# Expert phase of a GNN + MoE kernel: four-deep gather and output buffers, four tiles per loop trip, the transposed-input copy moved from ScalarE to VectorE, and a tighter slot-tile count

A Trainium2 kernel in raw Bass, reviewed for correctness before it was run.

## The reference

~~~python
import numpy as np
import jax
import jax.numpy as jnp
def _softmax(x, axis=-1):
    return jax.nn.softmax(x, axis=axis)
def _gelu(x):
    return jax.nn.gelu(x, approximate=True)
def _silu(x):
    return jax.nn.silu(x)
def _sigmoid(x):
    return jax.nn.sigmoid(x)
def _layernorm(x, axis=-1, eps=1e-05):
    m = jnp.mean(x, axis=axis, keepdims=True)
    v = jnp.var(x, axis=axis, keepdims=True)
    return (x - m) / jnp.sqrt(v + eps)
def _scatter_add(tgt, idx, src, axis=0):
    return tgt.at[idx].add(src)
def _segment_sum(src, seg, n):
    return jax.ops.segment_sum(src, seg, n)
kernel_name = 'mk_gnn_ffn_d1_gnn_r8_1b2186'
def setup_inputs(seed: int=0):
    np.random.seed(seed)
    _w = jnp.asarray
    def _rec_inputs():
        import jax
        import jax.numpy as jnp
        _gk = jax.random.key(seed)
        x = -0.0002117 + 1 * jax.random.normal(jax.random.fold_in(_gk, 1), (6250, 256), jnp.float32)
        src = jax.random.randint(jax.random.fold_in(_gk, 2), (100000,), 0, 6250, jnp.int32)
        dst = jax.random.randint(jax.random.fold_in(_gk, 3), (100000,), 0, 6250, jnp.int32)
        _o = jnp.argsort(dst, stable=True)
        src = src[_o]
        dst = dst[_o]
        return (x, src, dst)
    x, src, dst = _rec_inputs()
    def _L0_gnn_setup():
        import jax, jax.numpy as jnp
        import numpy as np
        NEG = -1000.0
        SLOPE = 0.01
        N_NODES, N_EDGES, D_IN, D_OUT, N_HEADS = (12500, 200000, 256, 64, 4)
        key = jax.random.key(seed)
        k0, k1, k2, k3, k4 = jax.random.split(key, 5)
        h = jax.random.normal(k0, (N_NODES, D_IN), jnp.float32)
        src = jax.random.randint(k1, (N_EDGES,), 0, N_NODES)
        dst = jax.random.randint(k2, (N_EDGES,), 0, N_NODES)
        W = jax.random.normal(k3, (N_HEADS, D_IN, D_OUT), jnp.float32) / np.sqrt(D_IN)
        att = jax.random.normal(k4, (N_HEADS, 2 * D_OUT), jnp.float32) / np.sqrt(2.0 * D_OUT)
        return {'h': h, 'W': W, 'att': att, 'src': src, 'dst': dst}
    _L0_gnn_all = _L0_gnn_setup()
    _L0_gnn_in = {k: v for k, v in _L0_gnn_all.items() if k in ('W', 'att')}
    del _L0_gnn_all
    def _L0_ffn_setup():
        import jax, jax.numpy as jnp
        import numpy as np
        E = 8
        K = 2
        D = 256
        H = 512
        DOUT = 256
        EPS = 1e-05
        key = jax.random.key(seed)
        ks = jax.random.split(key, 9)
        s = 0.02
        return {'x': jax.random.normal(ks[0], (4, 1024, D), jnp.float32), 'gamma': 1.0 + 0.05 * jax.random.normal(ks[1], (D,), jnp.float32), 'beta': 0.05 * jax.random.normal(ks[2], (D,), jnp.float32), 'Wr': 0.01 * jax.random.normal(ks[3], (D, E), jnp.float32), 'br': jnp.zeros((E,), jnp.float32), 'W1': s * jax.random.normal(ks[4], (E, D, H), jnp.float32), 'b1': s * jax.random.normal(ks[5], (E, H), jnp.float32), 'W2': s * jax.random.normal(ks[6], (E, H, DOUT), jnp.float32), 'b2': s * jax.random.normal(ks[7], (E, DOUT), jnp.float32)}
    _L0_ffn_all = _L0_ffn_setup()
    _L0_ffn_in = {k: v for k, v in _L0_ffn_all.items() if k in ('gamma', 'beta', 'Wr', 'br', 'W1', 'b1', 'W2', 'b2')}
    del _L0_ffn_all
    return {'x': x, 'src': src, 'dst': dst, 'L0_gnn_W': _L0_gnn_in['W'], 'L0_gnn_att': _L0_gnn_in['att'], 'L0_ffn_gamma': _L0_ffn_in['gamma'], 'L0_ffn_beta': _L0_ffn_in['beta'], 'L0_ffn_Wr': _L0_ffn_in['Wr'], 'L0_ffn_br': _L0_ffn_in['br'], 'L0_ffn_W1': _L0_ffn_in['W1'], 'L0_ffn_b1': _L0_ffn_in['b1'], 'L0_ffn_W2': _L0_ffn_in['W2'], 'L0_ffn_b2': _L0_ffn_in['b2']}
def reference(x, src, dst, L0_gnn_W, L0_gnn_att, L0_ffn_gamma, L0_ffn_beta, L0_ffn_Wr, L0_ffn_br, L0_ffn_W1, L0_ffn_b1, L0_ffn_W2, L0_ffn_b2):
    import jax
    import jax.numpy as jnp
    def _L0_gnn_ref(h, W, att, src, dst):
        import jax, jax.numpy as jnp
        import numpy as np
        NEG = -1000.0
        SLOPE = 0.01
        N_NODES, N_EDGES, D_IN, D_OUT, N_HEADS = (12500, 200000, 256, 64, 4)
        N = h.shape[0]
        H, _, F = W.shape
        z = jnp.einsum('nd,hdf->nhf', h, W)
        a_src, a_dst = (att[:, :F], att[:, F:])
        es = jnp.einsum('nhf,hf->nh', z, a_src)
        ed = jnp.einsum('nhf,hf->nh', z, a_dst)
        e = jax.nn.leaky_relu(es[src] + ed[dst], SLOPE)
        e = jnp.where(e == 0.0, NEG, e)
        m = jax.ops.segment_max(e, dst, num_segments=N)
        m = jnp.where(jnp.isfinite(m), m, 0.0)
        ex = jnp.exp(e - m[dst])
        denom = jax.ops.segment_sum(ex, dst, num_segments=N)
        safe = jnp.where(denom[dst] > 0.0, denom[dst], 1.0)
        alpha = ex / safe
        out = jax.ops.segment_sum(alpha[:, :, None] * z[src], dst, num_segments=N)
        return out.reshape(N, H * F)
    def _L0_ffn_ref(x, gamma, beta, Wr, br, W1, b1, W2, b2):
        import jax, jax.numpy as jnp
        import numpy as np
        E = 8
        K = 2
        D = 256
        H = 512
        DOUT = 256
        EPS = 1e-05
        mu = jnp.mean(x, axis=-1, keepdims=True)
        var = jnp.mean(jnp.square(x - mu), axis=-1, keepdims=True)
        xn = (x - mu) * jax.lax.rsqrt(var + EPS) * gamma + beta
        logits = jnp.einsum('bsd,de->bse', xn, Wr) + br
        top_vals, top_idx = jax.lax.top_k(logits, K)
        w = jax.nn.softmax(top_vals, axis=-1)
        w_full = jnp.einsum('bsk,bske->bse', w, jax.nn.one_hot(top_idx, E, dtype=w.dtype))
        y = jnp.zeros(x.shape[:-1] + (DOUT,), x.dtype)
        for e in range(E):
            h = jax.nn.gelu(jnp.einsum('bsd,dh->bsh', xn, W1[e]) + b1[e], approximate=False)
            y_e = jnp.einsum('bsh,hd->bsd', h, W2[e]) + b2[e]
            y = y + y_e * w_full[..., e, None]
        return y
    x = x + _L0_gnn_ref(_layernorm(x, axis=-1), L0_gnn_W, L0_gnn_att, src, dst)
    x = x + _L0_ffn_ref(_layernorm(x, axis=-1)[None], L0_ffn_gamma, L0_ffn_beta, L0_ffn_Wr, L0_ffn_br, L0_ffn_W1, L0_ffn_b1, L0_ffn_W2, L0_ffn_b2)[0]
    return x
_drawn_inputs = setup_inputs
def setup_inputs(seed=0):
    import zlib
    import numpy as np
    out = dict(_drawn_inputs(seed))
    spreads = {'L0_ffn_br': (0.0, 0.1)}
    factors = {'L0_ffn_gamma': 6.339, 'L0_ffn_beta': 5.221, 'L0_ffn_b1': 8.0, 'L0_ffn_b2': 4.402}
    for name, (base, spread) in spreads.items():
        noise = np.random.default_rng([zlib.crc32(name.encode()), seed]).standard_normal(out[name].shape)
        drawn = base * np.exp(spread * noise) if base else spread * noise
        out[name] = jnp.asarray(drawn.astype(out[name].dtype))
    for name, factor in factors.items():
        out[name] = (out[name] * factor).astype(out[name].dtype)
    return out
~~~

## The kernel before

This version passed the check below.

Parts that the change does not touch are left out, as marked.

~~~python
from contextlib import ExitStack
import concourse.bass as bass
from concourse import mybir
P = 128
F32 = mybir.dt.float32
I32 = mybir.dt.int32
ALU = mybir.AluOpType
ACT = mybir.ActivationFunctionType
AX_X = mybir.AxisListType.X
DVE_ONLY = (mybir.EngineType.DVE,)
PE_ONLY = (mybir.EngineType.PE,)
WHY_IN_RANGE = "the table is clamped on the chip to the buffer's range"
N_NODES, N_EDGES = 6250, 100000
D = 256
HEADS, HD = 4, 64
HB = HD + 1
ROW = HEADS * HB + HEADS
E, TOPK, HID = 8, 2, 512
NT = -(-N_NODES // P) + 1
NP = NT * P
PAD_ROW = (NT - 1) * P
ET = -(-N_EDGES // P)
PAD_DST = 8191
SB = 32
NB = -(-(ET + NT - 2) // SB)
NB += NB % 2
STEPS = NB * SB
SJ = -(-(STEPS + 1) // P)
SP = SJ * P
ST_ = TOPK * N_NODES // P + E + 1
ST_ += ST_ % 2
SLOTS = ST_ * P
BIG = 1e30
EPS = 1e-5
SLOPE, NEG = 0.01, -1000.0
class Chain:
    def __init__(self, eng, sem, base=0):
        self.eng, self.sem, self.base, self.n = eng, sem, base, 0
    def __call__(self, ins):
        self.n += 1
        ins.then_inc(self.sem, 1)
        self.eng.wait_ge(self.sem, self.base + self.n)
class Mem:
    def __init__(self, nc, ctx):
        self.nc, self.ctx = nc, ctx
    def sb(self, name, shape, dt=F32):
        return self.ctx.enter_context(self.nc.sbuf_tensor(name, shape, dt))
    def ps(self, name, shape):
        return self.ctx.enter_context(self.nc.psum_tensor(name, shape, F32))
    def sem(self, name):
        return self.ctx.enter_context(self.nc.semaphore(name))
    def sems(self, name, n):
        return [self.sem(f"{name}{i}") for i in range(n)]
def constants_phase(nc, K):
# ... lines 55 to 70 left out
def step_table_phase(nc, K, dram, src, dst):
    CH = ET // 2
    with ExitStack() as ctx:
# ... lines 74 to 161 left out
        def _(dve):
# ... lines 163 to 171 left out
            link(v.tensor_tensor(row[0:1, 1, :], row[0:1, 0, :], row[0:1, 1, :], ALU.subtract))
            v.tensor_tensor(row[0:1, 1, :], row[0:1, 1, :], tiles[0:1, 0, :], ALU.subtract).then_inc(row_done, 1)
            dve.wait_ge(bc_done, 1)
            for a in range(2):
# ... lines 176 to 204 left out
def chain_table_phase(nc, K):
    with ExitStack() as ctx:
# ... lines 207 to 216 left out
        def _(dve):
# ... lines 218 to 225 left out
            link(v.tensor_scalar(K["first_node"][:], pf[:, 0:NB], K["iota_col"][:, 0:1], None, ALU.is_equal))
def mean_and_rstd(nc, dve, link, stats, mean, rstd, tmp, var_ready, std_ready, n):
    v = nc.vector
    half = stats.rearrange("p t (o c) -> p t o c", o=2)
# ... lines 230 to 240 left out
def node_phase(nc, K, dram, x, W, att):
    ZC = HEADS * HD
    CHUNKS = 5
    TC = NT // CHUNKS
    with ExitStack() as ctx:
# ... lines 246 to 279 left out
        def _(pe):
# ... lines 281 to 285 left out
            with pe.Fori(0, NT // 2) as i:
                for u in range(2):
                    pe.wait_ge(xn_done, i * 2 + (u + 1))
                    for k in range(2):
                        mm = nc.tensor.transpose(t_ps[:, u, k * P:(k + 1) * P], xn[:, u, k * P:(k + 1) * P],
                                                 K["ident"][:])
                    mm.then_inc(xt_done, 1)
                    pe.wait_ge(xt_copied, i * 2 + (u + 1))
                    pe.wait_ge(z_free, i * 2 + (u + 1))
# ... lines 295 to 298 left out
        @block.scalar
        def _(act):
            act.wait_ge(var_ready, 1)
            nc.scalar.activation(rstd[:], rstd[:], ACT.Sqrt, bias=K["eps"][:, 0:1]).then_inc(std_ready, 1)
            with act.Fori(0, NT // 2) as i:
                for u in range(2):
                    act.wait_ge(xt_done, i * 2 + (u + 1))
                    act.wait_ge(z_free, i * 2 + (u + 1))
                    nc.scalar.copy(xT[:, u].rearrange("p k n -> p (k n)"), t_ps[:, u, 0:2 * P]).then_inc(xt_copied, 1)
        @block.vector
        def _(dve):
# ... lines 310 to 331 left out
            def normalise(t, u, count):
                dve.wait_ge(xt_done, count) if count is not None else None
                v.tensor_scalar(xn[:, u], xr[:, bass.ds(t, 1), :].rearrange("p a c -> p (a c)"),
                                mean[:, bass.ds(t, 1)], rstd[:, bass.ds(t, 1)],
# ... lines 336 to 368 left out
def graph_tables(nc, ctx):
    m = Mem(nc, ctx)
    return {
        "step_node": m.sb("step_node", [1, STEPS + SB], I32),
        "loc_dst": m.sb("loc_dst", [P, SP]),
        "src_idx": m.sb("src_idx", [P, SP], I32),
        "reset_fwd": m.sb("reset_fwd", [P, NB, P]),
        "reset_bwd": m.sb("reset_bwd", [P, NB, P]),
        "whole": m.sb("whole", [P, 2, NB]),
        "goes_on": m.sb("goes_on", [1, NB]), "first_node": m.sb("first_node", [P, NB]),
        "ed": m.sb("ed", [P, NT, HEADS]),
    }
def expert_buffers(nc, ctx):
    m = Mem(nc, ctx)
    return {
        "w1": m.sb("w1_all", [P, 2, E * HID]), "w2": m.sb("w2_all", [P, 4, E * D]),
        "b1": m.sb("b1_all", [P, E * HID]), "b2": m.sb("b2_all", [P, E * D]), "weights_in": m.sem("weights_in"),
        "tile_expert": m.sb("tile_expert", [1, ST_ + 2], I32), "slot_w": m.sb("slot_w", [ST_ + 2, P]),
        "xn_now": m.sb("xn_now", [P, 2, D]),
    }
def edge_phase(nc, K, dram):
    G4 = SB // 4
    S8 = SB // 8
    HK = HEADS * (SB + 1)
    Y = 4
    with ExitStack() as ctx:
        m = Mem(nc, ctx)
        rows = m.sb("edge_rows", [P, 2, SB, ROW])
        onehot = m.sb("onehot", [P, 2, SB, P])
        onehot_t = m.sb("onehot_t", [P, 2, 4, P])
        idx = m.sb("edge_idx", [P, 2, SB], I32)
        sc, sc2 = m.sb("scores", [P, HEADS, SB]), m.sb("scores2", [P, HEADS, SB])
        fwd, bwd, top = m.sb("fwd", [P, P]), m.sb("bwd", [P, P]), m.sb("top", [P, P])
# ... lines 402 to 409 left out
        y = m.sb("weighted", [P, Y, HEADS * HB])
        t_ps, ed_ps, e_ps = m.ps("oh_ps", [P, 2, 512]), m.ps("ed_ps", [P, 512]), m.ps("e_ps", [P, 512])
        small, out_ps = m.ps("small_ps", [P, 512]), m.ps("out_ps", [P, 2, 512])
        gath, rows_free, idx_c = m.sems("gathered", 2), m.sem("rows_free"), m.sem("idx_copied")
        issuing = m.sem("edge_gathers_issuing")
        oh_built, oh_free, oht_ps, oht_sb, oht_free = (m.sem("oh_built"), m.sem("oh_free"), m.sem("oht_ps"),
# ... lines 416 to 429 left out
        def _(pool):
            pool.sem_inc(rows_free, 2)
            with pool.Fori(0, NB // 2) as i:
                for u in range(2):
                    pool.wait_ge(rows_free, i * 2 + (u + 1))
                    nc.gpsimd.tensor_copy(idx[:, u], K["src_idx"][:, bass.ds(i * (2 * SB) + u * SB, SB)]
                                          ).then_inc(idx_c, 1)
                    pool.wait_ge(idx_c, i * 2 + (u + 1))
                    pool.sem_inc(issuing, 1)
                    for k in range(SB):
                        nc.gpsimd.indirect_dma_start(
                            out=rows[:, u, k, :], out_offset=None, in_=dram["z_table"],
                            in_offset=bass.IndirectOffsetOnAxis(ap=idx[:, u, k:k + 1], axis=0)
                        ).then_inc(gath[u], 16)
        @block.tensor
        def _(pe):
# ... lines 446 to 507 left out
        @block.scalar
        def _(act):
            def copy_turned(b, groups):
                for g in groups:
                    act.wait_ge(oht_ps, b * G4 + (g + 1))
                    act.wait_ge(ed_done, b * G4 + (g - 1)) if not isinstance(b, int) else (
                        act.wait_ge(ed_done, g - 1) if g >= 2 else None)
                    nc.scalar.copy(onehot_t[:, g % 2].rearrange("p q n -> p (q n)"), t_ps[:, g % 2, :]
                                   ).then_inc(oht_sb, 1)
            copy_turned(0, range(G4))
            with act.Fori(0, NB // 2) as i:
                for u in range(2):
                    b = i * 2 + u
                    act.wait_ge(dl_ready, b + 1)
                    nc.scalar.activation(g4[:], dl4[:], ACT.Exp).then_inc(g_done, 1)
                    act.wait_ge(x_turned, b + 1)
                    nc.scalar.activation(wt[:, u].rearrange("p h k -> p (h k)"), e_ps[:, 0:P], ACT.Exp
                                         ).then_inc(w_done, 1)
                    copy_turned(b + 1, range(G4))
        @block.vector
        def _(dve):
            v = nc.vector
            PER = 26
# ... lines 531 to 541 left out
            with dve.Fori(0, NB // 2) as i:
                for u in range(2):
# ... lines 544 to 546 left out
                    dve.wait_ge(ed_done, b * G4 + G4)
                    dve.wait_ge(gath[u], i * (16 * SB) + 16 * SB)
                    es = rows[:, u, :, HEADS * HB:ROW].rearrange("p k h -> p h k")
                    link(v.tensor_tensor(sc2[:], ed_ps[:, 0:P].rearrange("p (k h) -> p h k", h=HEADS), es, ALU.add))
# ... lines 551 to 633 left out
def token_phase(nc, K, M, dram, x, gamma, beta, Wr, br, W1, b1, W2, b2, out):
    CHUNKS = 10
    TC = NT // CHUNKS
    NR = NT * E
    KT = TOPK * NT
    acc, table = K["acc"], dram["slot_table"]
    with ExitStack() as ctx:
        m = Mem(nc, ctx)
        xin = m.sb("x_chunk", [P, 2, TC, D])
        stats, mean, rstd, tmp = (m.sb("stats2", [P, NT, 6]), m.sb("mean2", [P, NT]), m.sb("rstd2", [P, NT]),
                                  m.sb("ln_tmp2", [P, NT]))
        den, den2 = m.sb("den", [P, NT, HEADS]), m.sb("den2", [P, NT, HEADS])
        att = m.sb("att_out", [P, 2, D])
        gam, bet, br_b = m.sb("gamma_b", [P, D]), m.sb("beta_b", [P, D]), m.sb("br_b", [P, E])
        wr = m.sb("wr", [P, 2, E])
        xT = m.sb("xT2", [P, 2, 2, P])
        lg, lg2 = m.sb("logits", [P, NT, E]), m.sb("logits2", [P, NT, E])
        iota_e, valid = m.sb("iota_expert", [P, E]), m.sb("valid", [P, NT])
        tok_f, tok_i = m.sb("token_f", [P, NT]), m.sb("token_i", [P, NT], I32)
        best, which = m.sb("best", [P, TOPK, NT]), m.sb("which", [P, TOPK, NT])
        oh, cand = m.sb("expert_oh", [P, TOPK, NT, E]), m.sb("cand", [P, NT, E])
        tot, inc, keep = m.sb("tot", [P, E, KT]), m.sb("inc", [P, E, KT]), m.sb("keep", [P, E, KT])
        jt, gt = m.sb("jt", [P, ST_]), m.sb("gt", [P, E, ST_])
        ntl, ctl, base = m.sb("ntiles", [P, E]), m.sb("cum_tiles", [P, E]), m.sb("slot_base", [P, E])
        rank = m.sb("rank", [P, TOPK, NT, E])
        pos, pos_i = m.sb("pos", [P, TOPK, NT]), m.sb("pos_i", [P, NT, TOPK], I32)
        wgt, pay = m.sb("wgt", [P, TOPK, NT]), m.sb("payload", [P, NT, TOPK, 2], I32)
        pay_now, pos_now = m.sb("pay_now", [P, 2, TOPK, 2], I32), m.sb("pos_now", [P, 2, TOPK], I32)
        before = m.sb("before", [P, P])
        blank = m.sb("blank_slots", [ST_ + 2, P, 2], I32)
        exp_f = m.sb("tile_expert_f", [1, ST_ + 2, E])
        jrow = m.sb("tile_row", [1, ST_ + 2])
        exp_s = m.sb("tile_expert_s", [1, ST_ + 2])
        t_ps, l_ps, r_ps = m.ps("t2_ps", [P, 2, 512]), m.ps("l_ps", [P, 2, 512]), m.ps("r_ps", [P, 4, 512])
        small_in, w_in, x_in, x_used = m.sem("small_in"), M["weights_in"], m.sems("x2_in", 2), m.sem("x_used")
        dch, x1_done, x1_out, made = m.sem("dve_t"), m.sem("x1_done"), m.sem("x1_out"), m.sem("made")
        st_done, var_ready, std_ready, ach = m.sem("st_done"), m.sem("var2"), m.sem("std2"), m.sem("att_ch")
        xn_out, xt_done, xt_cp = m.sems("xn2_out", 2), m.sem("xt2_done"), m.sem("xt2_cp")
        l_done, l_free, ex_in, ex_out = m.sem("l_done"), m.sem("l_free"), m.sem("ex_in"), m.sem("ex_out")
        oh_done, r_done, blank_out, pay_done = (m.sem("oh_done"), m.sem("r_done"), m.sem("blank_out"),
                                                m.sem("pay_done"))
        issuing = m.sem("slot_scatters_issuing")
        now_c, scat, gb, norm_c = m.sem("now_c"), m.sems("scattered", 2), m.sem("gb"), m.sem("norm_c")
        block = ctx.enter_context(nc.Block())
        def tile(t):
            return acc[:, bass.ds(t, 1), 0:D].rearrange("p a f -> p (a f)")
        @block.sync
        def _(sp):
# ... lines 682 to 684 left out
            for o, a in ((gam, gamma), (bet, beta), (br_b, br)):
                sp.dma_start(o[:], a.rearrange("(o d) -> o d", o=1).broadcast_to([P, a.shape[0]])
                             ).then_inc(small_in, 16)
            sp.dma_start(wr[:], Wr.rearrange("(k p) e -> p k e", p=P)).then_inc(small_in, 16)
            for c in range(2, CHUNKS):
                sp.wait_ge(x_used, (c - 1) * TC)
                sp.dma_start(xin[:, c % 2], x[c * TC * P:(c + 1) * TC * P, :].rearrange("(t p) d -> p t d", p=P)
                             ).then_inc(x_in[c % 2], 16)
            sp.wait_ge(made, 1)
            sp.dma_start(table[0:(ST_ + 2) * P, :].rearrange("(t p) c -> t (p c)", p=P),
                         blank[:].rearrange("t p c -> t (p c)")).then_inc(blank_out, 16)
            for c in range(CHUNKS):
                sp.wait_ge(x_used, (c + 1) * TC)
                sp.dma_start(out[c * TC * P:(c + 1) * TC * P, :].rearrange("(t p) d -> p t d", p=P),
                             acc[:, c * TC:(c + 1) * TC, 0:D]).then_inc(x1_out, 16)
            with sp.Fori(0, NT // 2) as i:
                for u in range(2):
                    sp.wait_ge(norm_c, i * 2 + (u + 1))
                    sp.dma_start(dram["xn"][bass.ds((i * 2 + u) * P, P), :], M["xn_now"][:, u]).then_inc(xn_out[u], 16)
# ... lines 704 to 708 left out
        def _(pool):
            g = nc.gpsimd
            link = Chain(pool, gb)
            kw = dict(allow_small_or_imprecise_dtypes=True)
            link(g.iota(blank[:, :, 0], pattern=[[1, P]], base=PAD_ROW, channel_multiplier=0))
            link(g.memset(blank[:, :, 1], 0))
            pool.sem_inc(made, 1)
            link(g.iota(iota_e[:], pattern=[[1, E]], base=0, channel_multiplier=0, **kw))
            link(g.iota(tok_f[:], pattern=[[P, NT]], base=0, channel_multiplier=1, **kw))
            link(g.iota(tok_i[:], pattern=[[P, NT]], base=0, channel_multiplier=1))
            link(g.iota(jt[:], pattern=[[P, ST_]], base=0, channel_multiplier=0, **kw))
            link(g.iota(jrow[:], pattern=[[1, ST_ + 2]], base=0, channel_multiplier=0, **kw))
            link(g.memset(keep[:], 1.0))
            link(g.memset(keep[:, :, 0:1], 0.0))
            link(g.affine_select(out=before[:], in_=K["ones"][:], compare_op=ALU.is_gt, fill=0.0, base=0,
                                 pattern=[[1, P]], channel_multiplier=-1))
            pool.sem_inc(made, 1)
            pool.wait_ge(pay_done, 1)
            pool.wait_ge(blank_out, 16)
            def scatter_pair(i):
                for u in range(2):
                    if not isinstance(i, int):
                        pool.wait_ge(scat[u], i * (16 * TOPK))
                    g.tensor_copy(pay_now[:, u].rearrange("p k c -> p (k c)"),
                                  pay[:, bass.ds(i * 2 + u, 1)].rearrange("p a k c -> p (a k c)")).then_inc(now_c, 1)
                    g.tensor_copy(pos_now[:, u], pos_i[:, bass.ds(i * 2 + u, 1)].rearrange("p a k -> p (a k)")
                                  ).then_inc(now_c, 1)
                    pool.wait_ge(now_c, i * 4 + (2 * u + 2))
                    pool.sem_inc(issuing, 1)
                    for k in range(TOPK):
                        g.indirect_dma_start(out=table, in_=pay_now[:, u, k, :], in_offset=None,
                                             out_offset=bass.IndirectOffsetOnAxis(ap=pos_now[:, u, k:k + 1], axis=0)
                                             ).then_inc(scat[u], 16)
            scatter_pair(0)
            with pool.Fori(1, NT // 2) as i:
                scatter_pair(i)
            for u in range(2):
                pool.wait_ge(scat[u], 16 * TOPK * (NT // 2))
        @block.tensor
        def _(pe):
            pe.wait_ge(small_in, 64)
            with pe.Fori(0, NT // 2) as i:
                for u in range(2):
                    pe.wait_ge(norm_c, i * 2 + (u + 1))
                    for k in range(2):
                        mm = nc.tensor.transpose(t_ps[:, u, k * P:(k + 1) * P], M["xn_now"][:, u, k * P:(k + 1) * P],
                                                 K["ident"][:])
                    mm.then_inc(xt_done, 1)
                    pe.wait_ge(xt_cp, i * 2 + (u + 1))
                    pe.wait_ge(l_free, i * 2 + (u + 1))
                    for k in range(2):
# ... lines 760 to 769 left out
        @block.scalar
        def _(act):
            for k in range(2):
                act.dma_start(M["w1"][:, k].rearrange("p (e h) -> p e h", e=E),
# ... lines 774 to 781 left out
            for n in range(2):
                act.wait_ge(var_ready, n + 1)
                nc.scalar.activation(rstd[:], rstd[:], ACT.Sqrt, bias=K["eps"][:, 0:1]).then_inc(std_ready, 1)
            with act.Fori(0, NT // 2) as i:
                for u in range(2):
                    act.wait_ge(xt_done, i * 2 + (u + 1))
                    act.wait_ge(l_free, i * 2 + (u + 1))
                    nc.scalar.copy(xT[:, u].rearrange("p k n -> p (k n)"), t_ps[:, u, 0:2 * P]).then_inc(xt_cp, 1)
            act.wait_ge(ex_in, 1)
            nc.scalar.activation(wgt[:, 1, :], wgt[:, 1, :], ACT.Exp).then_inc(ex_out, 1)
            act.wait_ge(w_in, 16 * 8)
        @block.vector
        def _(dve):
# ... lines 795 to 801 left out
            for c in range(CHUNKS):
                dve.wait_ge(x_in[c % 2], 16 * (c // 2 + 1))
                with dve.Fori(0, TC) as i:
                    t = i + c * TC
                    a = acc[:, bass.ds(t, 1), :].rearrange("p a (h f) -> p (a h) f", h=HEADS)
                    v.tensor_tensor(att[:, 0].rearrange("p (h f) -> p h f", h=HEADS), a[:, :, 0:HD],
                                    den[:, bass.ds(t, 1), :].rearrange("p a h -> p (a h)").unsqueeze(2)
                                    .broadcast_to([P, HEADS, HD]), ALU.mult).then_inc(ach, 1)
                    dve.wait_ge(ach, t + 1)
                    v.tensor_tensor(tile(t), att[:, 0], xin[:, c % 2, bass.ds(i, 1), :].rearrange("p a d -> p (a d)"),
# ... lines 812 to 850 left out
            for k in range(TOPK):
# ... lines 852 to 859 left out
                if k == 0:
                    link(v.tensor_scalar(cand[:], oh[:, 0], -BIG, None, ALU.mult))
                    link(v.tensor_tensor(lg2[:], lg[:], cand[:], ALU.add))
                link(v.tensor_tensor(oh[:, k], oh[:, k], valid[:].unsqueeze(2).broadcast_to([P, NT, E]), ALU.mult))
            dve.sem_inc(oh_done, 1)
            v.tensor_tensor(wgt[:, 1, :], best[:, 1, :], best[:, 0, :], ALU.subtract).then_inc(ex_in, 1)
            dve.wait_ge(ex_out, 1)
            link(v.tensor_scalar(wgt[:, 0, :], wgt[:, 1, :], 1.0, None, ALU.add))
            link(v.reciprocal(wgt[:, 0, :], wgt[:, 0, :]))
            link(v.tensor_tensor(wgt[:, 1, :], wgt[:, 1, :], wgt[:, 0, :], ALU.mult))
            dve.wait_ge(r_done, 1)
            for k in range(TOPK):
                link(v.tensor_copy(tot[:, :, k * NT:(k + 1) * NT],
                                   r_ps[:, 2 + k, 0:NR].rearrange("p (t e) -> p e t", e=E)))
            fl = "p e s -> p (e s)"
            link(v.tensor_tensor_scan(inc[:].rearrange(fl), keep[:].rearrange(fl), tot[:].rearrange(fl), 0.0,
                                      ALU.mult, ALU.add))
            link(v.tensor_tensor(gt[:], inc[:, :, KT - 1:KT].broadcast_to([P, E, ST_]),
                                 jt[:].unsqueeze(1).broadcast_to([P, E, ST_]), ALU.is_gt))
            link(v.tensor_reduce(ntl[:], gt[:], AX_X, ALU.add))
            link(v.tensor_tensor_scan(ctl[:], K["ones"][:, 0:E], ntl[:], 0.0, ALU.mult, ALU.add))
            link(v.tensor_tensor(base[:], ctl[:], ntl[:], ALU.subtract))
            link(v.tensor_scalar(base[:], base[:], float(P), None, ALU.mult))
            link(v.tensor_tensor(inc[:], inc[:], tot[:], ALU.subtract))
            link(v.tensor_tensor(inc[:], inc[:], base[:].unsqueeze(2).broadcast_to([P, E, KT]), ALU.add))
            for k in range(TOPK):
                link(v.tensor_tensor(rank[:, k], r_ps[:, k, 0:NR].rearrange("p (t e) -> p t e", e=E),
                                     inc[:, :, k * NT:(k + 1) * NT].rearrange("p e t -> p t e"), ALU.add))
            link(v.tensor_tensor(rank[:], rank[:], oh[:], ALU.mult))
            link(v.tensor_reduce(pos[:], rank[:], AX_X, ALU.add))
            link(v.tensor_scalar(tmp[:], valid[:], 0.0, None, ALU.is_equal))
            link(v.tensor_scalar(mean[:], tok_f[:], float((ST_ + 2) * P - (NT - 2) * P), None, ALU.add))
            link(v.tensor_tensor(mean[:], mean[:], tmp[:], ALU.mult))
            link(v.tensor_scalar(tmp[:], tmp[:], 2.0 * P, None, ALU.mult))
            for k in range(TOPK):
                if k:
                    link(v.tensor_tensor(mean[:], mean[:], tmp[:], ALU.add))
                link(v.tensor_tensor(pos_i[:, :, k], pos[:, k], mean[:], ALU.add))
                link(v.tensor_copy(pay[:, :, k, 0], tok_i[:]))
                link(v.tensor_copy(pay[:, :, k, 1].bitcast(F32), wgt[:, k]))
            dve.sem_inc(pay_done, 1)
            link(v.tensor_tensor(exp_f[:], ctl[0:1].unsqueeze(1).broadcast_to([1, ST_ + 2, E]),
                                 jrow[:].unsqueeze(2).broadcast_to([1, ST_ + 2, E]), ALU.is_le))
            link(v.tensor_reduce(exp_s[:], exp_f[:], AX_X, ALU.add))
            link(v.tensor_scalar(M["tile_expert"][:], exp_s[:], float(E - 1), None, ALU.min))
def expert_phase(nc, K, M, dram, out):
    table = dram["slot_table"]
    with ExitStack() as ctx:
        m = Mem(nc, ctx)
        raw, rawf = m.sb("slots", [ST_ + 2, P, 2], I32), m.sb("slot_tok_f", [ST_ + 2, P])
        tok, wgt = m.sb("slot_token", [P, ST_ + 2], I32), m.sb("slot_weight", [P, ST_ + 2])
        g_idx, s_idx = m.sb("gather_idx", [P, 2], I32), m.sb("scatter_idx", [P, 2], I32)
        xg, xT = m.sb("xg", [P, 2, D]), m.sb("xgT", [P, 2, 2, P])
        hb, hg, hT = m.sb("h_biased", [P, 2, HID]), m.sb("h_gelu", [P, 2, HID]), m.sb("hT", [P, 2, 4, P])
        ysb = m.sb("y_out", [P, 2, D])
        x_ps, h_ps, t_ps, y_ps = (m.ps("x_ps", [P, 1, 512]), m.ps("h_ps", [P, 2, 512]), m.ps("ht_ps", [P, 2, 512]),
                                  m.ps("y_ps", [P, 2, 512]))
        s_ps = m.ps("s_ps", [P, 512])
        raw_in, dch, rawf_done, s_t, ready = (m.sem("raw_in"), m.sem("dve_x"), m.sem("rawf"), m.sem("s_t"),
                                              m.sem("slots_ready"))
        ic, gath, scat = m.sem("idx_c"), m.sems("xg_in", 2), m.sem("y_added")
        xt_done, xt_cp, h_done, hb_done, hg_done = (m.sem("xt3"), m.sem("xt3_cp"), m.sem("h_done"),
                                                    m.sem("hb_done"), m.sem("hg_done"))
        ht_done, ht_cp, y_done, yb_done, ysb_done, y_ps_free = (m.sem("ht_done"), m.sem("ht_cp"), m.sem("y_done"),
                                                                m.sem("yb_done"), m.sem("ysb_done"), m.sem("y_ps_free"))
        y_free, issuing = m.sem("y_free"), m.sem("indirect_issuing")
        block = ctx.enter_context(nc.Block())
        @block.sync
        def _(sp):
            sp.dma_start(raw[:].rearrange("t p c -> t (p c)"),
                         table[0:(ST_ + 2) * P, :].rearrange("(t p) c -> t (p c)", p=P)).then_inc(raw_in, 16)
        @block.gpsimd
        def _(pool):
            g = nc.gpsimd
            def gather(t, u, n):
                g.tensor_copy(g_idx[:, u:u + 1], tok[:, bass.ds(t, 1)]).then_inc(ic, 1)
                pool.wait_ge(ic, n + 1)
                pool.sem_inc(issuing, 1)
                g.indirect_dma_start(out=xg[:, u], out_offset=None, in_=dram["xn"],
                                     in_offset=bass.IndirectOffsetOnAxis(ap=g_idx[:, u:u + 1], axis=0)
                                     ).then_inc(gath[u], 16)
            pool.wait_ge(ready, 1)
            gather(0, 0, 0)
            gather(1, 1, 1)
            def pair(i):
                for u in range(2):
                    pool.wait_ge(xt_done, i * 2 + (u + 1))
                    gather(i * 2 + (u + 2), u, i * 4 + (2 * u + 2))
                    pool.wait_ge(ysb_done, i * 2 + (u + 1))
                    if u or not isinstance(i, int):
                        pool.wait_ge(scat, i * 32 + 16 * u)
                    pool.sem_inc(y_free, 1)
                    g.tensor_copy(s_idx[:, u:u + 1], tok[:, bass.ds(i * 2 + u, 1)]).then_inc(ic, 1)
                    pool.wait_ge(ic, i * 4 + (2 * u + 4))
                    pool.sem_inc(issuing, 1)
                    g.indirect_dma_start(out=out, in_=ysb[:, u], in_offset=None, compute_op=ALU.add,
                                         out_offset=bass.IndirectOffsetOnAxis(ap=s_idx[:, u:u + 1], axis=0)
                                         ).then_inc(scat, 16)
            pair(0)
            with pool.Fori(1, ST_ // 2) as i:
                pair(i)
            pool.wait_ge(scat, 16 * ST_)
            for u in range(2):
                pool.wait_ge(gath[u], 16 * (ST_ // 2 + 1))
        @block.tensor
        def _(pe):
            ident = K["ident"][:]
            pe.wait_ge(rawf_done, 1)
            n = ST_ + 2
            nc.tensor.transpose(s_ps[:, 0:n], rawf[:], ident[0:n, 0:n])
            nc.tensor.transpose(s_ps[:, P:P + n], M["slot_w"][0:n, :], ident[0:n, 0:n]).then_inc(s_t, 1)
            def turn_x(u, i, t):
                pe.wait_ge(gath[u], i * 16 + 16)
                if t is not None:
                    pe.wait_ge(xt_cp, t)
                for k in range(2):
                    mm = nc.tensor.transpose(x_ps[:, 0, k * P:(k + 1) * P], xg[:, u, k * P:(k + 1) * P], ident)
                mm.then_inc(xt_done, 1)
            def up(u, t, e):
                pe.wait_ge(xt_cp, t + 1)
                for k in range(2):
                    mm = nc.tensor.matmul(h_ps[:, u, :], xT[:, u, k, :],
                                          M["w1"][:, k, bass.ds(e * HID, HID)], start=(k == 0), stop=(k == 1))
                mm.then_inc(h_done, 1)
            def turn_h(u, t):
                pe.wait_ge(hg_done, t + 1)
                for k in range(4):
                    mm = nc.tensor.transpose(t_ps[:, u, k * P:(k + 1) * P], hg[:, u, k * P:(k + 1) * P], ident)
                mm.then_inc(ht_done, 1)
            def down(u, t, e):
                pe.wait_ge(ht_cp, t + 1)
                for k in range(4):
                    mm = nc.tensor.matmul(y_ps[:, u, 0:D], hT[:, u, k, :], M["w2"][:, k, bass.ds(e * D, D)],
                                          start=(k == 0), stop=(k == 3))
                mm.then_inc(y_done, 1)
            def experts(t, n):
                return nc.values_load_multi_w_load_instructions(
                    M["tile_expert"][0:1, bass.ds(t, n)], engines=PE_ONLY, min_val=0, max_val=E - 1,
                    skip_runtime_bounds_check_because=WHY_IN_RANGE)[1]
            turn_x(0, 0, None)
            up(0, 0, experts(0, 1)[0])
            turn_x(1, 0, 1)
            with pe.Fori(0, ST_ // 2) as i:
                ex = experts(i * 2, 3)
                for u in range(2):
                    t = i * 2 + u
                    turn_h(u, t)
                    pe.wait_ge(hb_done, t + 1)
                    up(1 - u, t + 1, ex[u + 1])
                    turn_x(u, i + 1, t + 2)
                    pe.wait_ge(y_ps_free, t + 1)
                    down(u, t, ex[u])
        @block.scalar
        def _(act):
            def copy_x(u, t):
                act.wait_ge(xt_done, t + 1)
                nc.scalar.copy(xT[:, u].rearrange("p k n -> p (k n)"), x_ps[:, 0, 0:2 * P]).then_inc(xt_cp, 1)
            copy_x(0, 0)
            copy_x(1, 1)
            with act.Fori(0, ST_ // 2) as i:
                for u in range(2):
                    t = i * 2 + u
                    act.wait_ge(hb_done, t + 2)
                    nc.scalar.activation(hg[:, u], hb[:, u], ACT.Gelu).then_inc(hg_done, 1)
                    copy_x(u, t + 2)
        @block.vector
        def _(dve):
            v = nc.vector
            link = Chain(dve, dch)
            dve.sem_inc(y_free, 1)
            dve.sem_inc(y_ps_free, 2)
            dve.sem_inc(hb_done, 1)
            dve.wait_ge(raw_in, 16)
            link(v.tensor_copy(M["slot_w"][0:ST_ + 2, :], raw[:, :, 1].bitcast(F32)))
            v.tensor_copy(rawf[:], raw[:, :, 0]).then_inc(rawf_done, 1)
            dve.wait_ge(s_t, 1)
            link(v.tensor_copy(tok[:], s_ps[:, 0:ST_ + 2]))
            link(v.tensor_copy(wgt[:], s_ps[:, P:P + ST_ + 2]))
            dve.sem_inc(ready, 1)
            dve.wait_ge(M["weights_in"], 16 * 8)
            def experts(t, n):
                return nc.values_load_multi_w_load_instructions(
                    M["tile_expert"][0:1, bass.ds(t, n)], engines=DVE_ONLY, min_val=0, max_val=E - 1,
                    skip_runtime_bounds_check_because=WHY_IN_RANGE)[1]
            def bias_h(u, t, e):
                dve.wait_ge(h_done, t + 1)
                v.tensor_tensor(hb[:, u], h_ps[:, u, :], M["b1"][:, bass.ds(e * HID, HID)], ALU.add
                                ).then_inc(hb_done, 1)
            bias_h(0, 0, experts(0, 1)[0])
            with dve.Fori(0, ST_ // 2) as i:
                ex = experts(i * 2, 3)
                for u in range(2):
                    t = i * 2 + u
                    dve.wait_ge(ht_done, t + 1)
                    v.tensor_copy(hT[:, u].rearrange("p k n -> p (k n)"), t_ps[:, u, :]).then_inc(ht_cp, 1)
                    bias_h(1 - u, t + 1, ex[u + 1])
                    dve.wait_ge(y_done, t + 1)
                    dve.wait_ge(y_free, t + 1)
                    v.tensor_tensor(ysb[:, u], y_ps[:, u, 0:D], M["b2"][:, bass.ds(ex[u] * D, D)], ALU.add
                                    ).then_inc(y_ps_free, 1)
                    dve.wait_ge(y_ps_free, t + 3)
                    v.tensor_scalar(ysb[:, u], ysb[:, u], wgt[:, bass.ds(t, 1)], None, ALU.mult).then_inc(ysb_done, 1)
def build(nc, x, src, dst, W, att, gamma, beta, Wr, br, W1, b1, W2, b2, out):
    def scratch(name, shape, dt):
        return nc.dram_tensor(name, shape, dt, kind="Internal").ap()
    dram = {
        "z_table": scratch("z_table", (NP, ROW), F32), "xn": scratch("xn_rows", (NP, D), F32),
        "step_edge_tile": scratch("step_edge_tile", (SP + 2,), I32),
        "step_node_tile": scratch("step_node_tile", (SP,), I32), "flags": scratch("step_flags", (2, SP, P), F32),
        "slot_table": scratch("slot_table", ((ST_ + 2 + 2 * TOPK) * P, 2), I32),
    }
    with ExitStack() as ctx:
        K = lasting(nc, ctx)
        constants_phase(nc, K)
        with ExitStack() as graph:
            K.update(graph_tables(nc, graph))
            step_table_phase(nc, K, dram, src, dst)
            chain_table_phase(nc, K)
            node_phase(nc, K, dram, x, W, att)
            edge_phase(nc, K, dram)
        M = expert_buffers(nc, ctx)
        token_phase(nc, K, M, dram, x, gamma, beta, Wr, br, W1, b1, W2, b2, out)
        expert_phase(nc, K, M, dram, out)
def kernel(x, src, dst, L0_gnn_W, L0_gnn_att, L0_ffn_gamma, L0_ffn_beta, L0_ffn_Wr, L0_ffn_br, L0_ffn_W1,
# ... lines 1084 to 1092 left out
    arrays = {
        "x": padded(x, (NP, D), 0), "src": padded(src, (ET * P,), 0).reshape(ET, P),
        "dst": padded(dst, (ET * P,), PAD_DST).reshape(ET, P), "W": L0_gnn_W, "att": L0_gnn_att,
        "gamma": L0_ffn_gamma, "beta": L0_ffn_beta, "Wr": L0_ffn_Wr, "br": L0_ffn_br, "W1": L0_ffn_W1,
        "b1": L0_ffn_b1, "W2": L0_ffn_W2, "b2": L0_ffn_b2,
    }
    arrays = {name: np.ascontiguousarray(a) for name, a in arrays.items()}
    nc = bacc.Bacc("TRN2", target_bir_lowering=False, num_devices=1)
    args = [nc.dram_tensor(name, a.shape, mybir.dt.from_np(a.dtype), kind="ExternalInput").ap()
            for name, a in arrays.items()]
    out = nc.dram_tensor("out", (NP, D), F32, kind="ExternalOutput").ap()
# ... lines 1104 to 1107 left out
~~~

## The change

The change deepens the pipeline of the expert phase. Gathered rows `xg` and results `ysb` get four slots (`XB = 4`) instead of two, so indirect gathers run further ahead and VectorE waits less for scatter-adds. The PSUM evacuation `copy_x` moves to VectorE, which leaves ScalarE with only the Gelu. The tile count becomes the exact worst case of per-expert padding rounded up to a multiple of four, and every table that was sized by `ST_ + 2` grows to `STX = ST_ + XB` for the look-ahead tiles.

~~~diff
--- before.py
+++ after.py
@@ -26,10 +26,12 @@
 NB += NB % 2
 STEPS = NB * SB
 SJ = -(-(STEPS + 1) // P)
 SP = SJ * P
-ST_ = TOPK * N_NODES // P + E + 1
-ST_ += ST_ % 2
+ST_ = (TOPK * N_NODES + E * (P - 1)) // P
+XB = 4
+ST_ += -ST_ % XB
+STX = ST_ + XB
 SLOTS = ST_ * P
 BIG = 1e30
 EPS = 1e-5
 SLOPE, NEG = 0.01, -1000.0
@@ -382,9 +384,9 @@
     m = Mem(nc, ctx)
     return {
         "w1": m.sb("w1_all", [P, 2, E * HID]), "w2": m.sb("w2_all", [P, 4, E * D]),
         "b1": m.sb("b1_all", [P, E * HID]), "b2": m.sb("b2_all", [P, E * D]), "weights_in": m.sem("weights_in"),
-        "tile_expert": m.sb("tile_expert", [1, ST_ + 2], I32), "slot_w": m.sb("slot_w", [ST_ + 2, P]),
+        "tile_expert": m.sb("tile_expert", [1, STX], I32), "slot_w": m.sb("slot_w", [STX, P]),
         "xn_now": m.sb("xn_now", [P, 2, D]),
     }
 def edge_phase(nc, K, dram):
     G4 = SB // 4
@@ -659,12 +661,12 @@
         pos, pos_i = m.sb("pos", [P, TOPK, NT]), m.sb("pos_i", [P, NT, TOPK], I32)
         wgt, pay = m.sb("wgt", [P, TOPK, NT]), m.sb("payload", [P, NT, TOPK, 2], I32)
         pay_now, pos_now = m.sb("pay_now", [P, 2, TOPK, 2], I32), m.sb("pos_now", [P, 2, TOPK], I32)
         before = m.sb("before", [P, P])
-        blank = m.sb("blank_slots", [ST_ + 2, P, 2], I32)
-        exp_f = m.sb("tile_expert_f", [1, ST_ + 2, E])
-        jrow = m.sb("tile_row", [1, ST_ + 2])
-        exp_s = m.sb("tile_expert_s", [1, ST_ + 2])
+        blank = m.sb("blank_slots", [STX, P, 2], I32)
+        exp_f = m.sb("tile_expert_f", [1, STX, E])
+        jrow = m.sb("tile_row", [1, STX])
+        exp_s = m.sb("tile_expert_s", [1, STX])
         t_ps, l_ps, r_ps = m.ps("t2_ps", [P, 2, 512]), m.ps("l_ps", [P, 2, 512]), m.ps("r_ps", [P, 4, 512])
         small_in, w_in, x_in, x_used = m.sem("small_in"), M["weights_in"], m.sems("x2_in", 2), m.sem("x_used")
         dch, x1_done, x1_out, made = m.sem("dve_t"), m.sem("x1_done"), m.sem("x1_out"), m.sem("made")
         st_done, var_ready, std_ready, ach = m.sem("st_done"), m.sem("var2"), m.sem("std2"), m.sem("att_ch")
@@ -690,9 +692,9 @@
                 sp.wait_ge(x_used, (c - 1) * TC)
                 sp.dma_start(xin[:, c % 2], x[c * TC * P:(c + 1) * TC * P, :].rearrange("(t p) d -> p t d", p=P)
                              ).then_inc(x_in[c % 2], 16)
             sp.wait_ge(made, 1)
-            sp.dma_start(table[0:(ST_ + 2) * P, :].rearrange("(t p) c -> t (p c)", p=P),
+            sp.dma_start(table[0:STX * P, :].rearrange("(t p) c -> t (p c)", p=P),
                          blank[:].rearrange("t p c -> t (p c)")).then_inc(blank_out, 16)
             for c in range(CHUNKS):
                 sp.wait_ge(x_used, (c + 1) * TC)
                 sp.dma_start(out[c * TC * P:(c + 1) * TC * P, :].rearrange("(t p) d -> p t d", p=P),
@@ -716,9 +718,9 @@
             link(g.iota(iota_e[:], pattern=[[1, E]], base=0, channel_multiplier=0, **kw))
             link(g.iota(tok_f[:], pattern=[[P, NT]], base=0, channel_multiplier=1, **kw))
             link(g.iota(tok_i[:], pattern=[[P, NT]], base=0, channel_multiplier=1))
             link(g.iota(jt[:], pattern=[[P, ST_]], base=0, channel_multiplier=0, **kw))
-            link(g.iota(jrow[:], pattern=[[1, ST_ + 2]], base=0, channel_multiplier=0, **kw))
+            link(g.iota(jrow[:], pattern=[[1, STX]], base=0, channel_multiplier=0, **kw))
             link(g.memset(keep[:], 1.0))
             link(g.memset(keep[:, :, 0:1], 0.0))
             link(g.affine_select(out=before[:], in_=K["ones"][:], compare_op=ALU.is_gt, fill=0.0, base=0,
                                  pattern=[[1, P]], channel_multiplier=-1))
@@ -887,9 +889,9 @@
                                      inc[:, :, k * NT:(k + 1) * NT].rearrange("p e t -> p t e"), ALU.add))
             link(v.tensor_tensor(rank[:], rank[:], oh[:], ALU.mult))
             link(v.tensor_reduce(pos[:], rank[:], AX_X, ALU.add))
             link(v.tensor_scalar(tmp[:], valid[:], 0.0, None, ALU.is_equal))
-            link(v.tensor_scalar(mean[:], tok_f[:], float((ST_ + 2) * P - (NT - 2) * P), None, ALU.add))
+            link(v.tensor_scalar(mean[:], tok_f[:], float(STX * P - (NT - 2) * P), None, ALU.add))
             link(v.tensor_tensor(mean[:], mean[:], tmp[:], ALU.mult))
             link(v.tensor_scalar(tmp[:], tmp[:], 2.0 * P, None, ALU.mult))
             for k in range(TOPK):
                 if k:
@@ -897,28 +899,28 @@
                 link(v.tensor_tensor(pos_i[:, :, k], pos[:, k], mean[:], ALU.add))
                 link(v.tensor_copy(pay[:, :, k, 0], tok_i[:]))
                 link(v.tensor_copy(pay[:, :, k, 1].bitcast(F32), wgt[:, k]))
             dve.sem_inc(pay_done, 1)
-            link(v.tensor_tensor(exp_f[:], ctl[0:1].unsqueeze(1).broadcast_to([1, ST_ + 2, E]),
-                                 jrow[:].unsqueeze(2).broadcast_to([1, ST_ + 2, E]), ALU.is_le))
+            link(v.tensor_tensor(exp_f[:], ctl[0:1].unsqueeze(1).broadcast_to([1, STX, E]),
+                                 jrow[:].unsqueeze(2).broadcast_to([1, STX, E]), ALU.is_le))
             link(v.tensor_reduce(exp_s[:], exp_f[:], AX_X, ALU.add))
             link(v.tensor_scalar(M["tile_expert"][:], exp_s[:], float(E - 1), None, ALU.min))
 def expert_phase(nc, K, M, dram, out):
     table = dram["slot_table"]
     with ExitStack() as ctx:
         m = Mem(nc, ctx)
-        raw, rawf = m.sb("slots", [ST_ + 2, P, 2], I32), m.sb("slot_tok_f", [ST_ + 2, P])
-        tok, wgt = m.sb("slot_token", [P, ST_ + 2], I32), m.sb("slot_weight", [P, ST_ + 2])
-        g_idx, s_idx = m.sb("gather_idx", [P, 2], I32), m.sb("scatter_idx", [P, 2], I32)
-        xg, xT = m.sb("xg", [P, 2, D]), m.sb("xgT", [P, 2, 2, P])
+        raw, rawf = m.sb("slots", [STX, P, 2], I32), m.sb("slot_tok_f", [STX, P])
+        tok, wgt = m.sb("slot_token", [P, STX], I32), m.sb("slot_weight", [P, STX])
+        g_idx, s_idx = m.sb("gather_idx", [P, XB], I32), m.sb("scatter_idx", [P, XB], I32)
+        xg, xT = m.sb("xg", [P, XB, D]), m.sb("xgT", [P, 2, 2, P])
         hb, hg, hT = m.sb("h_biased", [P, 2, HID]), m.sb("h_gelu", [P, 2, HID]), m.sb("hT", [P, 2, 4, P])
-        ysb = m.sb("y_out", [P, 2, D])
+        ysb = m.sb("y_out", [P, XB, D])
         x_ps, h_ps, t_ps, y_ps = (m.ps("x_ps", [P, 1, 512]), m.ps("h_ps", [P, 2, 512]), m.ps("ht_ps", [P, 2, 512]),
                                   m.ps("y_ps", [P, 2, 512]))
         s_ps = m.ps("s_ps", [P, 512])
         raw_in, dch, rawf_done, s_t, ready = (m.sem("raw_in"), m.sem("dve_x"), m.sem("rawf"), m.sem("s_t"),
                                               m.sem("slots_ready"))
-        ic, gath, scat = m.sem("idx_c"), m.sems("xg_in", 2), m.sem("y_added")
+        ic, gath, scat = m.sem("idx_c"), m.sems("xg_in", XB), m.sem("y_added")
         xt_done, xt_cp, h_done, hb_done, hg_done = (m.sem("xt3"), m.sem("xt3_cp"), m.sem("h_done"),
                                                     m.sem("hb_done"), m.sem("hg_done"))
         ht_done, ht_cp, y_done, yb_done, ysb_done, y_ps_free = (m.sem("ht_done"), m.sem("ht_cp"), m.sem("y_done"),
                                                                 m.sem("yb_done"), m.sem("ysb_done"), m.sem("y_ps_free"))
@@ -926,9 +928,9 @@
         block = ctx.enter_context(nc.Block())
         @block.sync
         def _(sp):
             sp.dma_start(raw[:].rearrange("t p c -> t (p c)"),
-                         table[0:(ST_ + 2) * P, :].rearrange("(t p) c -> t (p c)", p=P)).then_inc(raw_in, 16)
+                         table[0:STX * P, :].rearrange("(t p) c -> t (p c)", p=P)).then_inc(raw_in, 16)
         @block.gpsimd
         def _(pool):
             g = nc.gpsimd
             def gather(t, u, n):
@@ -938,40 +940,40 @@
                 g.indirect_dma_start(out=xg[:, u], out_offset=None, in_=dram["xn"],
                                      in_offset=bass.IndirectOffsetOnAxis(ap=g_idx[:, u:u + 1], axis=0)
                                      ).then_inc(gath[u], 16)
             pool.wait_ge(ready, 1)
-            gather(0, 0, 0)
-            gather(1, 1, 1)
-            def pair(i):
-                for u in range(2):
-                    pool.wait_ge(xt_done, i * 2 + (u + 1))
-                    gather(i * 2 + (u + 2), u, i * 4 + (2 * u + 2))
-                    pool.wait_ge(ysb_done, i * 2 + (u + 1))
+            for u in range(XB):
+                gather(u, u, u)
+            def tiles(i):
+                for u in range(XB):
+                    pool.wait_ge(xt_done, i * XB + (u + 1))
+                    gather(i * XB + (u + XB), u, i * (2 * XB) + (2 * u + XB))
+                    pool.wait_ge(ysb_done, i * XB + (u + 1))
                     if u or not isinstance(i, int):
-                        pool.wait_ge(scat, i * 32 + 16 * u)
+                        pool.wait_ge(scat, i * (16 * XB) + 16 * u)
                     pool.sem_inc(y_free, 1)
-                    g.tensor_copy(s_idx[:, u:u + 1], tok[:, bass.ds(i * 2 + u, 1)]).then_inc(ic, 1)
-                    pool.wait_ge(ic, i * 4 + (2 * u + 4))
+                    g.tensor_copy(s_idx[:, u:u + 1], tok[:, bass.ds(i * XB + u, 1)]).then_inc(ic, 1)
+                    pool.wait_ge(ic, i * (2 * XB) + (2 * u + XB + 2))
                     pool.sem_inc(issuing, 1)
                     g.indirect_dma_start(out=out, in_=ysb[:, u], in_offset=None, compute_op=ALU.add,
                                          out_offset=bass.IndirectOffsetOnAxis(ap=s_idx[:, u:u + 1], axis=0)
                                          ).then_inc(scat, 16)
-            pair(0)
-            with pool.Fori(1, ST_ // 2) as i:
-                pair(i)
+            tiles(0)
+            with pool.Fori(1, ST_ // XB) as i:
+                tiles(i)
             pool.wait_ge(scat, 16 * ST_)
-            for u in range(2):
-                pool.wait_ge(gath[u], 16 * (ST_ // 2 + 1))
+            for u in range(XB):
+                pool.wait_ge(gath[u], 16 * (ST_ // XB + 1))
         @block.tensor
         def _(pe):
             ident = K["ident"][:]
             pe.wait_ge(rawf_done, 1)
-            n = ST_ + 2
+            n = STX
             nc.tensor.transpose(s_ps[:, 0:n], rawf[:], ident[0:n, 0:n])
             nc.tensor.transpose(s_ps[:, P:P + n], M["slot_w"][0:n, :], ident[0:n, 0:n]).then_inc(s_t, 1)
             def turn_x(u, i, t):
                 pe.wait_ge(gath[u], i * 16 + 16)
-                if t is not None:
+                if not isinstance(t, int) or t:
                     pe.wait_ge(xt_cp, t)
                 for k in range(2):
                     mm = nc.tensor.transpose(x_ps[:, 0, k * P:(k + 1) * P], xg[:, u, k * P:(k + 1) * P], ident)
                 mm.then_inc(xt_done, 1)
@@ -995,47 +997,41 @@
             def experts(t, n):
                 return nc.values_load_multi_w_load_instructions(
                     M["tile_expert"][0:1, bass.ds(t, n)], engines=PE_ONLY, min_val=0, max_val=E - 1,
                     skip_runtime_bounds_check_because=WHY_IN_RANGE)[1]
-            turn_x(0, 0, None)
+            turn_x(0, 0, 0)
             up(0, 0, experts(0, 1)[0])
             turn_x(1, 0, 1)
-            with pe.Fori(0, ST_ // 2) as i:
-                ex = experts(i * 2, 3)
-                for u in range(2):
-                    t = i * 2 + u
-                    turn_h(u, t)
+            with pe.Fori(0, ST_ // XB) as i:
+                ex = experts(i * XB, XB + 1)
+                for u in range(XB):
+                    t = i * XB + u
+                    h, n = u % 2, (u + 2) % XB
+                    turn_h(h, t)
                     pe.wait_ge(hb_done, t + 1)
-                    up(1 - u, t + 1, ex[u + 1])
-                    turn_x(u, i + 1, t + 2)
+                    up(1 - h, t + 1, ex[u + 1])
+                    turn_x(n, i + (u + 2) // XB, t + 2)
                     pe.wait_ge(y_ps_free, t + 1)
-                    down(u, t, ex[u])
+                    down(h, t, ex[u])
         @block.scalar
         def _(act):
-            def copy_x(u, t):
-                act.wait_ge(xt_done, t + 1)
-                nc.scalar.copy(xT[:, u].rearrange("p k n -> p (k n)"), x_ps[:, 0, 0:2 * P]).then_inc(xt_cp, 1)
-            copy_x(0, 0)
-            copy_x(1, 1)
-            with act.Fori(0, ST_ // 2) as i:
-                for u in range(2):
-                    t = i * 2 + u
-                    act.wait_ge(hb_done, t + 2)
-                    nc.scalar.activation(hg[:, u], hb[:, u], ACT.Gelu).then_inc(hg_done, 1)
-                    copy_x(u, t + 2)
+            with act.Fori(0, ST_ // XB) as i:
+                for u in range(XB):
+                    act.wait_ge(hb_done, i * XB + (u + 2))
+                    nc.scalar.activation(hg[:, u % 2], hb[:, u % 2], ACT.Gelu).then_inc(hg_done, 1)
         @block.vector
         def _(dve):
             v = nc.vector
             link = Chain(dve, dch)
-            dve.sem_inc(y_free, 1)
+            dve.sem_inc(y_free, XB - 1)
             dve.sem_inc(y_ps_free, 2)
             dve.sem_inc(hb_done, 1)
             dve.wait_ge(raw_in, 16)
-            link(v.tensor_copy(M["slot_w"][0:ST_ + 2, :], raw[:, :, 1].bitcast(F32)))
+            link(v.tensor_copy(M["slot_w"][0:STX, :], raw[:, :, 1].bitcast(F32)))
             v.tensor_copy(rawf[:], raw[:, :, 0]).then_inc(rawf_done, 1)
             dve.wait_ge(s_t, 1)
-            link(v.tensor_copy(tok[:], s_ps[:, 0:ST_ + 2]))
-            link(v.tensor_copy(wgt[:], s_ps[:, P:P + ST_ + 2]))
+            link(v.tensor_copy(tok[:], s_ps[:, 0:STX]))
+            link(v.tensor_copy(wgt[:], s_ps[:, P:P + STX]))
             dve.sem_inc(ready, 1)
             dve.wait_ge(M["weights_in"], 16 * 8)
             def experts(t, n):
                 return nc.values_load_multi_w_load_instructions(
@@ -1044,19 +1040,26 @@
             def bias_h(u, t, e):
                 dve.wait_ge(h_done, t + 1)
                 v.tensor_tensor(hb[:, u], h_ps[:, u, :], M["b1"][:, bass.ds(e * HID, HID)], ALU.add
                                 ).then_inc(hb_done, 1)
+            def copy_x(u, t):
+                dve.wait_ge(xt_done, t + 1)
+                v.tensor_copy(xT[:, u].rearrange("p k n -> p (k n)"), x_ps[:, 0, 0:2 * P]).then_inc(xt_cp, 1)
+            copy_x(0, 0)
             bias_h(0, 0, experts(0, 1)[0])
-            with dve.Fori(0, ST_ // 2) as i:
-                ex = experts(i * 2, 3)
-                for u in range(2):
-                    t = i * 2 + u
+            copy_x(1, 1)
+            with dve.Fori(0, ST_ // XB) as i:
+                ex = experts(i * XB, XB + 1)
+                for u in range(XB):
+                    t = i * XB + u
+                    h = u % 2
                     dve.wait_ge(ht_done, t + 1)
-                    v.tensor_copy(hT[:, u].rearrange("p k n -> p (k n)"), t_ps[:, u, :]).then_inc(ht_cp, 1)
-                    bias_h(1 - u, t + 1, ex[u + 1])
+                    v.tensor_copy(hT[:, h].rearrange("p k n -> p (k n)"), t_ps[:, h, :]).then_inc(ht_cp, 1)
+                    bias_h(1 - h, t + 1, ex[u + 1])
+                    copy_x(h, t + 2)
                     dve.wait_ge(y_done, t + 1)
                     dve.wait_ge(y_free, t + 1)
-                    v.tensor_tensor(ysb[:, u], y_ps[:, u, 0:D], M["b2"][:, bass.ds(ex[u] * D, D)], ALU.add
+                    v.tensor_tensor(ysb[:, u], y_ps[:, h, 0:D], M["b2"][:, bass.ds(ex[u] * D, D)], ALU.add
                                     ).then_inc(y_ps_free, 1)
                     dve.wait_ge(y_ps_free, t + 3)
                     v.tensor_scalar(ysb[:, u], ysb[:, u], wgt[:, bass.ds(t, 1)], None, ALU.mult).then_inc(ysb_done, 1)
 def build(nc, x, src, dst, W, att, gamma, beta, Wr, br, W1, b1, W2, b2, out):
@@ -1065,9 +1068,9 @@
     dram = {
         "z_table": scratch("z_table", (NP, ROW), F32), "xn": scratch("xn_rows", (NP, D), F32),
         "step_edge_tile": scratch("step_edge_tile", (SP + 2,), I32),
         "step_node_tile": scratch("step_node_tile", (SP,), I32), "flags": scratch("step_flags", (2, SP, P), F32),
-        "slot_table": scratch("slot_table", ((ST_ + 2 + 2 * TOPK) * P, 2), I32),
+        "slot_table": scratch("slot_table", ((STX + 2 * TOPK) * P, 2), I32),
     }
     with ExitStack() as ctx:
         K = lasting(nc, ctx)
         constants_phase(nc, K)
~~~

## The check

The check is the build for the chip, then a run in the instruction-level simulator with its race detector on. The run must end, and the outputs must be finite and agree with the reference within bounds. The ways it can end:

A. it passes
B. a data race: two accesses to the same memory (SBUF, PSUM or DRAM) that nothing orders, a PSUM bank conflict among them
C. a semaphore race: a wait that different increments can meet, or an increment or clear that is not ordered with a wait and can change what the wait sees
D. deadlock or hang: instructions wait on each other for ever, whether the build finds the cycle, the simulator stops, or the run times out
E. NaN or inf turns up in an output or on the way
F. wrong values: finite, but they differ from the reference by more than the check allows
G. a read of memory that was never written or still holds another tile's data, or an access out of bounds
H. the build refuses the kernel: no space, an operand or instruction that the hardware rules do not allow, or a check of the builder such as low-precision accumulation
I. the chip stops the program with an error

## The review, before the run

**Sizes.** `(12500 + 8*127)//128` is 105, which bounds the sum of per-expert ceilings. It rounds to `ST_` = 108, and `STX` = 112. 112 fits the partition limit of `raw`, `rawf`, `slot_w` and `blank`. `s_ps` uses columns 0:112 and 128:240 of one bank.

Invalid tokens 6250..6399 map to `STX*P` + 106..255, plus 256 for the second choice. `slot_table` has `(STX + 4)*P` rows, so they stay inside it and above the 112 tiles that are read. `blank` covers all of `table[0:STX*P]`, so `raw` reads no unwritten row.

**Pool counts.** Four prologue gathers bring `ic` to 4. Tile t = 4i+u waits for 8i+2u+5 and then 8i+2u+6, which are exact. The largest column of `tok` read is 26*4+3+4 = 111. Each `gath[u]` receives 1+27 gathers, and the last wait is 16*28.

**xg and g_idx.** Gather t+4 reuses slot u after `pool.wait_ge(xt_done, i * XB + (u + 1))`. PE raises that count only after waiting on `gath[u]`, so one gather per semaphore is in flight. PE reads tile t+2 from slot `(u + 2) % XB` with block `i + (u + 2) // XB`. At t = 107 this is slot 1 at 16*28, which matches. Tiles 110 and 111 are gathered but unread, and the pool's final waits cover them.

**ysb and s_idx.** `y_free` starts at `XB - 1` = 3. VectorE tile t waits for t+1, so it needs pool tile t-3, which first waits `scat` ≥ 16(t-3). Scatter t-4, the last user of that slot, has then landed. The skipped wait at tile 0 only releases tile 3, a first use. The `ready` wait orders the two sources of `y_free`. Scatter-adds remain serial because tile t waits 16t.

**x_ps and xT, now copied by VectorE.** `turn_x` for t+2 waits `xt_cp` ≥ t+2, so tile t+1 has left the single bank. `copy_x(h, t + 2)` overwrites `xT[:, h]` after `bias_h` has waited `h_done` ≥ t+2, which follows `up` of tile t.

**hg, the place that deserves least trust.** ScalarE lost its `xt_done` wait and now waits only `hb_done` ≥ t+2. Gelu t overwrites the slot read by `turn_h` of t-2. `bias_h` of t runs in VectorE trip t-1 after `dve.wait_ge(ht_done, t + 1)` with that trip's value, meaning `ht_done` ≥ t. So `turn_h` of t-1, and hence t-2, is complete. The transitive chain PE → VectorE → ScalarE closes it. The reverse hazard on `hb` closes through `hg_done` → `turn_h` → `ht_done`.

**Other PSUM.**
- `h_ps` is guarded by `hb_done` ≥ t+1 (initial 1).
- `t_ps` is guarded by the earlier `ht_cp` wait in `down`.
- `y_ps` is guarded by `y_ps_free` (initial 2).
- `hT` is guarded by `y_done`.
- The banks are 1+2+2+2+1 = 8, and ScalarE no longer touches PSUM here.

**Deadlock.** In the prologue, turn 0, copy 0, up 0, bias 0, turn 1 and copy 1 agree on both engines. In trip t, PE `up` needs copy t+1 from VectorE trip t-1. VectorE `copy_x` of t+2 needs `turn_x`, which PE issues before `down`. The gather for t+2 comes from pool tile t-2, after its wait `xt_done` ≥ t-1 and behind pool tile t-3, which needs `ysb` of t-3 and `scat` ≥ 16(t-3). No cycle forms.

**Build.** `experts(i * XB, XB + 1)` reads columns up to 108 of 112. It loads five register values at once instead of three, and a limit on that cannot be seen in the code shown. The expert phase gains about 4 KiB per partition. The token phase, the tighter of the two, gains about 0.23 KiB on an estimated 197 KiB, under the roughly 208 KiB usable that the Trainium skill's SBUF page states.

**Numerics.** The copy is plain fp32 on either engine, and order within a row's accumulation is unchanged. Blank slots use distinct padded rows, so one scatter never repeats an index.

A 0.88, B 0.03, C 0.02, D 0.02, E 0.005, F 0.015, G 0.01, H 0.015, I 0.005

Forecast: A

## The result

The version passed the check.

## Which parts matter

Each of these was run through the same check:

- the change without its part at lines 901 to 920 (from `link(v.tensor_tensor(exp_f[:], ctl[0:1].unsqueeze(1).broadcast_to([1, `) of the kernel before: was refused by the build ("AssertionError: Failed to broadcast [[112, 1], [1, 112], [1, 1]] to [1, 110, 8] /   line 1107, in kernel: build(nc, *args, out) /   line 1084, in build: token_phase(nc, K, M, dram, x, gamma, beta, Wr, br, W1, b1, W2, b2, out)")
- the change without its part at lines 930 to 963 (from `table[0:(ST_ + 2) * P, :].rearrange("(t p) c -> t (p c)", p=P)).then_i`) of the kernel before: was refused by the build ("AssertionError: in_.size() = 28160, out.size() = 28672 in_.shape = (110, 256), out.shape = (112, 256) /   line 1107, in kernel: build(nc, *args, out) /   line 1085, in build: expert_phase(nc, K, M, dram, out)")
- the change without its part at lines 968 to 1024 (from `n = ST_ + 2`) of the kernel before: was refused by the build ("AssertionError: matmul contraction dimension (K) mismatch: lhsT has 112, rhs has 110 /   line 1113, in kernel: build(nc, *args, out) /   line 1091, in build: expert_phase(nc, K, M, dram, out)")

## Why

The version passed, and the expert phase is printed whole enough to trace the orderings.

**Output slots.** `dve.sem_inc(y_free, XB - 1)` starts the count at 3, and VectorE tile t waits for t+1. It therefore needs t-2 increments, the last from pool tile t-3. That tile first waits `scat` ≥ 16(t-3), so scatters 0 to t-4 have landed before VectorE overwrites slot t % 4. Starting at `XB` instead would make this wait require only pool tile t-4, so the wait by itself would not cover scatter t-4 (not run).

**Scatter-adds.** `pool.wait_ge(scat, i * (16 * XB) + 16 * u)` is 16t. Each accumulating DMA waits for the one before it, so deeper buffers did not put two on `out` at once. It also means the single `scat` semaphore never counts two DMAs in flight.

**Gather slots.** The gather of t+4 follows `pool.wait_ge(xt_done, i * XB + (u + 1))`, which PE raises only after it has read tile t. PE reads tile t+2 with `turn_x(n, i + (u + 2) // XB, t + 2)`. For u = 2 and 3 the block number moves on by one. With plain `i` there, PE could pass on the slot's earlier gather and transpose old rows (not run).

**The moved copy.** In the VectorE prologue `copy_x(0, 0)` comes first and `bias_h(0, 0, experts(0, 1)[0])` second. In the reverse order the bias would wait for `h_done`, which PE raises in `up`. PE would wait there for `xt_cp`, raised by the copy standing behind the bias on VectorE. That is a deadlock (not run). In the loop, `copy_x(h, t + 2)` follows a bias that has waited `h_done` ≥ t+2, so `up` of tile t has finished with `xT[:, h]`. The single bank `x_ps` is held by the `xt_cp` wait in `turn_x`.

**The dropped ScalarE wait.** ScalarE no longer waits for `xt_done`. Gelu of tile t waits `hb_done` ≥ t+2, so the bias of tile t is done. VectorE issued that bias after waiting `ht_done` ≥ t. PE had therefore finished `turn_h` of t-1, and of t-2, the last reader of this `hg` slot. The removed wait had implied the same order, since PE issues `turn_x` of t+1 after `turn_h` of t-1, but it was not needed to protect `hg`.

**Sizes.** At most 105 slot tiles can be needed, and `ST_` is 108. Gathers run to tile 111, so `tok` needs all `STX` = 112 columns. Padding tokens go to rows 106 to 511 past `STX*P`, inside the `(STX + 2 * TOPK) * P` rows.

**What the partial runs decide.** Each of the three was refused by the build over a size:
- `Failed to broadcast [[112, 1], [1, 112], [1, 1]] to [1, 110, 8]`
- `in_.size() = 28160, out.size() = 28672`
- `lhsT has 112, rhs has 110`

With the new `ST_`, an old `ST_ + 2` is 110, against 112 elsewhere. These runs show that the three uses named in the messages must change with the rest, and that the builder catches these mismatches. None got as far as running, so they test no semaphore count. The orderings above rest on the code and on the clean pass of the full change. Whether the change is faster is not shown.

## On a chip

No chip run and no timing is shown, so the gain from four slots and from moving the copy to VectorE remains open. The one-at-a-time scatter-adds follow what the Trainium skill's DMA page asks, namely that an accumulate on the same bytes wait for the earlier DMA's full semaphore count. That page and the code support the ordering on a chip, but no run does.

## The review in hindsight

The forecast was right. The deciding step was "The transitive chain PE → VectorE → ScalarE closes it". It followed the removed `xt_done` wait to the accesses it might have ordered and found another chain that covers them. The counts for `y_free`, `gath` and `scat` were worked out with numbers and agree with the code.

One real flaw lies in the summary, not the reasoning: the title speaks of "a tighter slot-tile count". The bound before rounding falls from 106 to 105, but rounding to a multiple of four gives 108, against 106 before, so the phase runs two tiles more. The review's own figures showed the 108 and did not compare it with the old value.

The open doubt about loading five register values at once was rightly kept small; the build accepted it.

## What to carry to other kernels

When a buffer gets more slots, recompute the initial credit and the tile that each wait really reaches, and check that the slot's last reader is covered, including where the slot index wraps into the next trip. When work moves to another engine, check its place in that engine's order against what its peers wait for, and find what else orders every access that a deleted wait used to precede. When a size constant changes, check every use: the three partial runs here were refused over 110 against 112, but such a refusal says nothing about the semaphore counts.
